# A change to a kernel

A Trainium2 kernel in Tile. Each change is traced through the code before it is run; then its result is given, and at the end why.

## The inputs

From the reference program:

~~~python
kernel_name = 'mk_seq_postln_d2_jaxref_r8_9fad40'
~~~

The reference program's inputs, by name, type and shape:

~~~text
L0_attn_x: float32 [32, 256, 128]
L0_attn_Wq: float32 [128, 128]
L0_attn_Wk: float32 [128, 128]
L0_attn_Wv: float32 [128, 128]
L0_attn_Wp: float32 [128, 128]
L0_attn_bp: float32 [128]
L0_attn_rel_embed: float32 [256, 128]
L0_ffn_router_w: float32 [128, 14]
L0_ffn_rms_w: float32 [14, 128]
L0_ffn_w1: float32 [14, 128, 256]
L0_ffn_w2: float32 [14, 256, 128]
L0_ffn_rms_w_s: float32 [2, 128]
L0_ffn_w1_s: float32 [2, 128, 256]
L0_ffn_w2_s: float32 [2, 256, 128]
L1_attn_ln1_g: float32 [128]
L1_attn_ln1_b: float32 [128]
L1_attn_Wk: float32 [128, 128]
L1_attn_Wv: float32 [128, 128]
L1_attn_Wr: float32 [128, 128]
L1_attn_Wo: float32 [128, 128]
L1_attn_time_decay: float32 [128]
L1_attn_time_first: float32 [128]
L1_attn_mix_k: float32 [128]
L1_attn_mix_v: float32 [128]
L1_attn_mix_r: float32 [128]
L1_attn_ln2_g: float32 [128]
L1_attn_ln2_b: float32 [128]
L1_attn_Wfk: float32 [128, 512]
L1_attn_Wfv: float32 [512, 128]
L1_attn_Wfr: float32 [128, 128]
L1_ffn_ln1_w: float32 [128]
L1_ffn_ln1_b: float32 [128]
L1_ffn_in_proj_w: float32 [384, 128]
L1_ffn_in_proj_b: float32 [384]
L1_ffn_out_proj_w: float32 [128, 128]
L1_ffn_out_proj_b: float32 [128]
L1_ffn_ln2_w: float32 [128]
L1_ffn_ln2_b: float32 [128]
L1_ffn_router_w: float32 [8, 128]
L1_ffn_w1: float32 [8, 128, 256]
L1_ffn_w2: float32 [8, 256, 128]
~~~

## The kernel

This version passes the check below. Parts that the changes do not touch are left out, as marked.

~~~python
import math
from contextlib import ExitStack
import concourse.bass as bass
import concourse.tile as tile
from concourse import mybir
from concourse.masks import make_identity
F32 = mybir.dt.float32
AF = mybir.ActivationFunctionType
ALU = mybir.AluOpType
AX = mybir.AxisListType
PSUM = bass.MemoryType.PSUM
P = 128
B, N, D, NH, HD = 32, 256, 128, 16, 8
OCT = 4
OB = 8
NT = 16
# ... lines 17 to 23 left out
class Kernel:
    def __init__(self, ctx, tc, ins, out):
        self.ctx, self.tc, self.nc = ctx, tc, tc.nc
        self.ins, self.out = ins, out
# ... lines 28 to 38 left out
        self.rest = [
            hbm.tile([OCT, P, OB, D], F32, tag=f"rest{hf}", name=f"rest{hf}") for hf in range(2)
        ]
        self.constants()
        self.X = [
            self.cst.tile([P, NT, D], F32, tag=f"X{o}", name=f"X{o}") for o in range(OCT)
# ... lines 45 to 59 left out
    def load_x(self, o):
        src = self.ins["L0_attn_x"][OB * o : OB * (o + 1)]
# ... lines 62 to 110 left out
    def affine(self, out, in_, scale, bias):
        self.turn += 1
        if self.turn % 2:
            self.nc.scalar.activation(out, in_, AF.Identity, bias=bias, scale=scale)
        else:
            self.nc.vector.tensor_scalar(out, in_, scale, bias, ALU.mult, ALU.add)
    def col(self, name):
        ap = self.ins[name]
# ... lines 119 to 121 left out
    def row(self, name, pool=None):
        t = (pool or self.w).tile([P, D], F32, tag=f"r_{name}", name=f"r_{name}")
        self.nc.sync.dma_start(out=t, in_=self.ins[name].partition_broadcast(P))
        return t
    def mat(self, name, pool=None):
        ap = self.ins[name]
# ... lines 128 to 132 left out
    def inv_std(self, total, eps, n, scale=1.0 / D):
        sd = self.stat("sd", [n])
        self.nc.gpsimd.tensor_scalar(sd, total, scale, eps, ALU.mult, ALU.add)
# ... lines 136 to 165 left out
    def apply(self, out, x, n, mv, r):
# ... lines 167 to 169 left out
        for t in range(n):
            nc.scalar.activation(
                out[:, t, :], x[:, t, :], AF.Identity,
                bias=shift[:, t : t + 1], scale=r[:, t : t + 1],
# ... lines 174 to 186 left out
    def again(self, out, var, r, n, eps=LN_EPS, scale=1.0):
# ... lines 188 to 190 left out
        self.nc.gpsimd.tensor_scalar(v, v, scale, eps, ALU.mult, ALU.add)
# ... lines 192 to 194 left out
        for t0 in range(0, n, 4):
# ... lines 196 to 200 left out
    def softmax_small(self, out, logits, n, e):
# ... lines 202 to 206 left out
        nc.scalar.activation(out, out, AF.Exp)
# ... lines 208 to 244 left out
    def rel_attention(self):
        nc, tc = self.nc, self.tc
        U = OCT * NH
        with ExitStack() as ctx:
            wp = ctx.enter_context(tc.tile_pool(name="a_w", bufs=1))
            one = ctx.enter_context(tc.tile_pool(name="a_1", bufs=1))
            two = ctx.enter_context(tc.tile_pool(name="a_2", bufs=2))
            hbm = ctx.enter_context(
                tc.tile_pool(name="a_d", bufs=2, space=bass.MemoryType.DRAM)
            )
            rt = ctx.enter_context(tc.tile_pool(name="a_r", bufs=1))
# ... lines 256 to 278 left out
                half[:, :, :, 0, :].rearrange("p f b j -> p j f b"),
                AX.XY, ALU.add,
            )
            ke = [
                wp.tile([P, 4, N + 8], F32, tag=f"ke{hg}", name=f"ke{hg}") for hg in range(4)
            ]
            rel = self.ins["relT"].rearrange("(h d) r -> d h r", d=HD)
            for hg in range(4):
                for i in range(8):
                    nc.scalar.dma_start(
                        out=ke[hg][64 + HD * i : 64 + HD * (i + 1)],
                        in_=rel[:, 4 * hg : 4 * hg + 4, 8 - i : 8 - i + N + 8],
                    )
            pbuf, qt, vbuf = [], [], []
            for i in range(2):
                t = wp.tile([P, 2, 8 * N], F32, tag=f"qt{i}", name=f"qt{i}")
                nc.vector.memset(t, 0.0)
                qt.append(t)
                t = wp.tile([P, NT, 9 * NH + 23], F32, tag=f"v{i}", name=f"v{i}")
                nc.gpsimd.memset(t, 1.0)
                vbuf.append(t)
                t = wp.tile([P, 24 * P], F32, tag=f"pbuf{i}", name=f"pbuf{i}")
                nc.gpsimd.memset(t, 0.0)
                pbuf.append(t)
            for o in range(1, OCT):
                self.load_x(o)
            scratch = {}
            def prepare(o):
                x = self.X[o]
                qd, qpd, kd = (
                    hbm.tile([P, OB * N], F32, tag=n, name=n) for n in ("qd", "qpd", "kd")
                )
                scratch[o] = tuple(
                    t.rearrange("(h d) (b n) -> d h b n", d=HD, b=OB) for t in (qd, qpd, kd)
                )
                xt = one.tile([P, OB, N], F32, tag="xt", name="xt")
                for t0 in range(0, NT, 4):
                    ps = ps_g.tile([P, 4, P], F32, tag="g", name="ps_x")
                    for t in range(4):
                        nc.tensor.transpose(ps[:, t, :], x[:, t0 + t, :], ident)
                    b = t0 // 2
                    self.copy(
                        xt[:, b : b + 2, :], ps.rearrange("p (b f) t -> p b (f t)", f=2)
                    )
                    yield
                for w, dram in ((wq, qd), (wk, kd)):
                    s = one.tile([P, OB, N], F32, tag="st", name="st", bufs=2)
                    for b in range(0, OB, 2):
                        ps = ps_g.tile([P, 2, N], F32, tag="g", name="ps_p")
                        nc.tensor.matmul(ps, w, xt[:, b : b + 2, :], start=True, stop=True)
                        if w is wq:
                            self.copy(
                                s[:, b : b + 2, :].rearrange("p b (i t) -> p b i t", i=8),
                                ps.rearrange("p b (t i) -> p b i t", i=8),
                            )
                        else:
                            self.copy(s[:, b : b + 2, :], ps)
                        if b + 2 < OB:
                            yield
                    nc.sync.dma_start(out=dram, in_=s.rearrange("p b n -> p (b n)"))
                    if w is wq:
                        sp = one.tile([P, 8, OB, 32], F32, tag="st", name="sp", bufs=2)
                        sv = s.rearrange("p b (i t) -> p i b t", i=8)
                        nc.gpsimd.memset(sp[:, 0, :, 0:1], 0.0)
                        nc.gpsimd.tensor_copy(sp[:, 0, :, 1:32], sv[:, 7, :, 0:31])
                        nc.gpsimd.tensor_copy(sp[:, 1:8], sv[:, 0:7])
                        nc.sync.dma_start(out=qpd, in_=sp.rearrange("p i b t -> p (i b t)"))
                    yield
                v = vbuf[o % 2]
                for t0 in range(0, NT, 4):
                    ps = ps_g.tile([P, 4, D], F32, tag="g", name="ps_v")
                    for t in range(4):
                        b, f = divmod(t0 + t, 2)
                        nc.tensor.matmul(
                            ps[:, t, :], xt[:, b, P * f : P * (f + 1)], wv,
                            start=True, stop=True,
                        )
                    self.copy(
                        v[:, t0 : t0 + 4, 0 : 9 * NH].rearrange("p t (h r) -> p t h r", r=9)[
                            :, :, :, 0:HD
# ... lines 359 to 364 stand in the diff
                t = qt[hp % 2]
                hs = slice(2 * hp, 2 * hp + 2)
                tv = t.rearrange("p h (b i t) -> p h b i t", b=OB, i=8)
                for r in range(8):
                    nc.sync.dma_start(
                        out=t[HD * r : HD * (r + 1), :, N * r : N * (r + 1)], in_=q[:, hs, r, :]
                    )
                    for h2 in range(2):
                        nc.sync.dma_start(
                            out=tv[64 + HD * r : 64 + HD * (r + 1), h2, :, r, :],
                            in_=qp[:, 2 * hp + h2, r, :].rearrange("d (b t) -> d b t", t=32),
                        )
            def load_keys(o, hg):
                k = scratch[o][2]
                for b in range(OB):
                    nc.sync.dma_start(
                        out=ke[hg][HD * b : HD * (b + 1), :, 0:N],
                        in_=k[:, 4 * hg : 4 * hg + 4, b, :],
                    )
            class Scores:
                pass
            def begin(u):
                s = Scores()
                s.o, s.h = divmod(u, NH)
                s.bank = [
                    ps_sc.tile([P, 512], F32, tag=f"sc{i}", name=f"sc{i}") for i in range(5)
                ]
                s.at, s.seen = {}, set()
                for i, gs in enumerate(self.SPANS):
                    off = 0
                    for g in gs:
                        s.at[g] = (i, off)
                        off += 16 * (g + 1)
                s.nb = two.tile([P, 16], F32, tag="nb", name="nb", bufs=3)
                s.prob = pbuf[u % 2]
                return s
            def term(s, rows, g, f):
                i, off = s.at[g]
                w = 16 * (g + 1)
                t = 2 * g + f
                r = slice(64 * rows, 64 * rows + 64)
                lhs = qt[(s.h // 2) % 2][r, s.h % 2].rearrange("p (m t) -> p m t", t=32)[:, :, t]
                first = 248 - 8 * t if rows else 0
                rhs = ke[s.h // 4][r, s.h % 4, first : first + w]
                key = (i, f)
                done = (rows, g, f)
                nc.tensor.matmul(
                    s.bank[i][64 * f : 64 * f + 64, off : off + w], lhs, rhs,
                    start=key not in s.seen,
                    stop=(1 - rows, g, f) in s.seen,
                    skip_group_check=True,
                )
                s.seen.add(key)
                s.seen.add(done)
            def sweep(s, odd):
                for g in (14, 12, 0, 2, 10, 8, 6, 4):
                    for f in range(2):
                        term(s, 0, g + odd, f)
                        term(s, 1, g + 1 - odd, f)
            def soften(s):
                for i, gs in enumerate(self.SPANS):
                    for g in gs:
                        w = 16 * (g + 1)
                        off = s.at[g][1]
                        pr = s.prob[:, self.p_off(g) : self.p_off(g) + w]
                        nb = s.nb[:, g : g + 1]
                        nc.vector.tensor_tensor_reduce(
# ... lines 432 to 438 stand in the diff
                    for k in range(4):
                        g, jb = (s0 + k, 0) if s0 + k < 16 else (s0 + k - 8, 1)
                        at = self.p_off(g) + P * jb
                        nc.tensor.transpose(ps[:, k, :], s.prob[:, at : at + P], ident)
                    self.copy(s.pt[:, s0 : s0 + 4, :], ps)
            def attend(s):
                v = vbuf[s.o % 2]
                ptv = s.pt.rearrange("p s (f b i) -> p (s f) b i", f=2, b=OB)
                av = ps_g.tile([P, 2, N], F32, tag="g", name="av")
                for bh in range(2):
                    for f in range(2):
                        for bl in range(4):
                            b = 4 * bh + bl
                            nc.tensor.matmul(
                                av[32 * bl : 32 * bl + 32, bh, P * f :],
                                v[:, 2 * b + f, 9 * s.h : 9 * s.h + 32],
                                ptv[:, 32 * f : (32 if f == 0 else 48), b, :],
                                start=(f == 0), stop=(f == 1),
                            )
                s.av = two.tile([P, 4, P], F32, tag="avs", name="avs")
                self.copy(s.av, av.rearrange("p b (f t) -> p (b f) t", f=2))
                if s.o == 1 and s.h < 2 * ZERO:
                    zero = two.tile([P, P], F32, tag="zero", name="zero")
                    nc.vector.tensor_tensor(zero, s.av[:, 0], s.av[:, 0], ALU.is_lt)
                    self.zero_slots(s.h, zero)
            outs = {}
            def combine(s):
                if s.h == 0:
                    outs[s.o] = two.tile([P, NT, D], F32, tag="o", name="o")
                ps = ps_g.tile([P, 4, P], F32, tag="g", name="ps_c")
                for k in range(4):
                    nc.tensor.transpose(ps[:, k, :], s.av[:, k, :], ident)
                pv = ps.rearrange("p k (b r) -> p (k b) r", r=32)
                rc = two.tile([P, NT], F32, tag="rc", name="rc")
                nc.vector.reciprocal(rc, pv[:, :, HD])
                nc.vector.tensor_tensor(
                    outs[s.o][:, :, HD * s.h : HD * (s.h + 1)], pv[:, :, 0:HD],
                    bc(rc.unsqueeze(2), [P, NT, HD]), ALU.mult,
                )
            def project(o):
                x = self.X[o]
                xv = x.rearrange("p (a b f) c -> p a f b c", a=2, f=2)
                nc.gpsimd.tensor_add(x, x, bc(bp.unsqueeze(1), [P, NT, D]))
                for k in range(4):
                    ps = ps_g.tile([P, 4, P], F32, tag="g", name="ps_o")
                    for b in range(4):
                        nc.tensor.transpose(ps[:, b, :], outs[o][:, 4 * k + b, :], ident)
                    ot = two.tile([P, 4, P], F32, tag="ot", name="ot")
                    self.copy(ot, ps)
                    yield
                    ps = ps_g.tile([P, 4, D], F32, tag="g", name="ps_w")
                    for b in range(4):
                        nc.tensor.matmul(ps[:, b, :], ot[:, b, :], wo, start=True, stop=True)
                    xk = xv[:, k // 2, k % 2]
                    nc.vector.tensor_tensor(xk, xk, ps, ALU.add)
                    yield
                sq = one.tile([P, NT, D], F32, tag="st", name="sq", bufs=2)
# ... lines 496 to 502 stand in the diff
                    yield from self.route0(
# ... lines 504 to 509 stand in the diff
                    ]
                    used = [0, 0]
                    def tile(tag, shape):
                        n = math.prod(shape[1:])
                        i = 0 if used[0] + n <= NT * D else 1
                        ap = room[i][0 : shape[0], used[i] : used[i] + n]
                        used[i] += n
                        assert used[i] <= NT * D
                        if len(shape) == 3:
                            ap = ap.rearrange("p (a b) -> p a b", b=shape[2])
# ... lines 520 to 526 stand in the diff
                load_keys(0, hg)
            load_queries(0, 0)
            load_queries(0, 1)
            work = []
            def background(n):
                while n > 0 and work:
                    steps = work.pop(0)
                    try:
                        next(steps)
                    except StopIteration:
                        continue
                    work.append(steps)
                    n -= 1
# ... lines 540 to 545 stand in the diff
                    if prev is not None:
                        prev.pt = one.tile([P, 24, P], F32, tag="pt", name="pt")
                    if s is not None:
                        sweep(s, 1)
                    if two_back is not None:
                        combine(two_back)
                        if two_back.h == NH - 1:
                            work.append(finish(two_back.o))
# ... lines 554 to 561 stand in the diff
                        prev = None
# ... lines 563 to 572 stand in the diff
                        if s.h % 2 == 1 and o1 < OCT:
                            load_queries(o1, hp)
                        if s.o + 1 < OCT and s.h >= 13:
                            for hg in {13: (0, 1), 14: (2,), 15: (3,)}[s.h]:
                                load_keys(s.o + 1, hg)
                    one_back, two_back = s, prev
                background(1000)
                for _ in sends[0]:
                    pass
    def load_weights(self):
        nc = self.nc
        self.w = self.ctx.enter_context(self.tc.tile_pool(name="w", bufs=1))
        w, ins = self.w, self.ins
        self.scale2 = w.tile([P, B * N // P], F32, tag="scale2", name="scale2")
        self.rms = w.tile([P, 16], F32, tag="rms", name="rms")
        nc.sync.dma_start(out=self.rms[:, 0:14], in_=ins["rmsT"])
        nc.sync.dma_start(out=self.rms[:, 14:16], in_=ins["rmssT"])
        self.r_mats = {
            n: self.mat(f"L1_attn_{n}") for n in ("Wk", "Wv", "Wr", "Wo", "Wfk", "Wfr")
        }
        self.wfv = w.tile([P, 4, D], F32, tag="wfv", name="wfv")
        nc.sync.dma_start(
            out=self.wfv, in_=ins["L1_attn_Wfv"].rearrange("(k p) e -> p k e", p=P)
        )
        self.r_cols = {
            n: self.col(f"L1_attn_{n}")
            for n in (
                "ln1_g", "ln1_b", "ln2_g", "ln2_b", "time_decay", "time_first",
                "mix_k", "mix_v", "mix_r",
            )
        }
        self.f_cols = {n: self.col(f"L1_ffn_{n}") for n in ("ln1_w", "ln1_b", "ln2_w", "ln2_b")}
        self.f_bias = w.tile([P, 3], F32, tag="f_bias", name="f_bias")
        nc.sync.dma_start(
            out=self.f_bias, in_=ins["L1_ffn_in_proj_b"].rearrange("(k p) -> p k", p=P)
        )
        self.in_proj = self.mat("inT")
        self.out_proj = self.mat("outT")
        self.router1 = self.mat("router1T")
    def experts(self, pools, xt, acc, gates, w1, w2, n_gated, n_plain, func):
        nc = self.nc
        ps_h, ps_y, work = pools
        def up(e):
            parts = []
            for c in range(2):
                ps = ps_h.tile([P, 512], F32, tag="h", name="ps_h")
                nc.tensor.matmul(
                    ps, w1[:, e, P * c : P * (c + 1)], xt, start=True, stop=True
                )
                a = work.tile([P, 512], F32, tag="hid", name="hid", bufs=6)
                nc.scalar.activation(a, ps, func)
                parts.append(a)
            return parts
        def down(e, parts):
            y = ps_y.tile([P, 4, D], F32, tag="y", name="ps_y")
            for t in range(4):
                for c in range(2):
                    nc.tensor.matmul(
                        y[:, t, :], parts[c][:, P * t : P * (t + 1)], w2[:, e, c, :],
                        start=(c == 0), stop=(c == 1),
                    )
            if e >= n_gated:
                nc.vector.tensor_tensor(acc, acc, y, ALU.add)
                return
            for t in range(4):
                nc.vector.scalar_tensor_tensor(
                    acc[:, t, :], y[:, t, :], gates[:, t, e : e + 1], acc[:, t, :],
                    ALU.mult, ALU.add,
                )
        last = None
        for e in range(n_gated + n_plain):
            parts = up(e)
            if last is not None:
                down(*last)
            last = (e, parts)
            yield True
        down(*last)
    @staticmethod
    def tile_count(e, T=HALF):
        return -(-((2 * P * T + e * (P - 1)) // P) // 4) * 4
# ... lines 653 to 681 left out
        T, tiles = HALF, self.tile_count(e)
# ... lines 683 to 699 left out
    def slots(self, consts, tile, ps_pool, tag, s, e, where, expert):
        nc = self.nc
        T = s[0].shape[1]
        tiles = self.tile_count(e, T)
# ... lines 704 to 707 left out
        yield True
# ... lines 709 to 712 left out
        before = ps_pool.tile([P, T, e], F32, tag=tag, name="ps_before")
        nc.tensor.matmul(before, tri, both, start=True, stop=True)
# ... lines 715 to 727 left out
        last = tile("d_last", [P, e])
        nc.vector.tensor_tensor_scan(last, ones[:, 0:e], count, 0.0, ALU.mult, ALU.add)
        first = tile("d_first", [P, e])
        nc.vector.tensor_tensor(first, last, count, ALU.subtract)
# ... lines 732 to 735 left out
        slot = tile("d_slot", [P, 2, T])
# ... lines 737 to 742 left out
        nc.vector.tensor_tensor(
            ends, bc(last[0:1].unsqueeze(1), shape), bc(number.unsqueeze(2), shape), ALU.is_le
# ... lines 745 to 749 left out
    def scatter(self, rows, src, where, tiles, done):
        nc, tc = self.nc, self.tc
        for n, t in enumerate(tiles):
            for k in range(2):
# ... lines 754 to 757 left out
                for other in done:
                    tc.declare_no_dep(i.ins, other.ins, reason="no two tokens share a slot")
                done.append(i)
# ... lines 761 to 767 left out
    ):
        nc, tc = self.nc, self.tc
        ps_t, ps_h, ps_y, work = pools
# ... lines 771 to 774 left out
        def load():
            g = next(numbers, None)
            if g is None:
                return False
            x = work.tile([P, 4, P], F32, tag="sx", name="sx", bufs=4)
            i = nc.sync.dma_start(out=x, in_=part(rows, g))
            for s in sent:
                tc.add_manual_dep(
                    i.ins, s.ins.name,
                    mybir.DependencyInfo(
                        mybir.DependencyClass.Sync, mybir.DependencyReason.DATA
                    ),
                    reason="rows come in any order",
                )
            loaded.append(x)
            return True
        def turned():
# ... lines 792 to 795 left out
            xt = work.tile([P, 4, P], F32, tag="sxt", name="sxt", bufs=2)
            put(xt, ps)
            return xt
        def fetch(g):
            if g == groups:
                return None
            _, at = nc.values_load_multi_w_load_instructions(
                expert[0:1, 4 * g : 4 * g + 4], engines=[mybir.EngineType.PE, fetcher.engine],
                min_val=0, max_val=512 * (e - 1),
                skip_runtime_bounds_check_because="a minimum with the last expert is taken",
            )
            w1 = []
            for t in range(4):
                w1.append(work.tile([P, 256], F32, tag="w1t", name="w1t", bufs=10))
                src = wf[:, bass.ds(at[t], 256)]
                if fetcher is nc.scalar:
                    nc.scalar.copy(w1[t], src)
                else:
                    nc.vector.tensor_copy(w1[t], src)
            return at, w1
        def up(w1, xt):
            parts = []
            for t2 in range(0, 4, 2):
                ps = ps_h.tile([P, 2, 2, P], F32, tag="h", name="ps_sh")
                for t in range(2):
                    for c in range(2):
                        nc.tensor.matmul(
                            ps[:, t, c, :], w1[t2 + t][:, P * c : P * (c + 1)],
                            xt[:, t2 + t, :], start=True, stop=True,
                        )
                h = work.tile([P, 4, P], F32, tag="shid", name="shid", bufs=4)
                nc.scalar.activation(h.rearrange("p (t c) n -> p t c n", t=2), ps, func)
                parts.append(h)
            return parts
        def down(g, at, parts):
            y = ps_y.tile([P, 4, D], F32, tag="y", name="ps_sy")
            for t in range(4):
                for c in range(2):
                    nc.tensor.matmul(
                        y[:, t, :], parts[t // 2][:, 2 * (t % 2) + c, :],
                        wf[:, bass.ds(at[t] + (256 + P * c), P)],
                        start=(c == 0), stop=(c == 1),
                    )
            ys = work.tile([P, 4, D], F32, tag="sy", name="sy", bufs=2)
            copy(ys, y)
            nc.sync.dma_start(out=part(results, g), in_=ys)
        def run(ahead=None):
            while len(loaded) < 3:
                load()
            xt, last = turned(), None
            here, later = fetch(0), fetch(1)
            for g in range(groups):
                at, w1 = here
                parts = up(w1, xt)
                here, later = later, fetch(min(g + 2, groups))
                if not load() and ahead is not None:
                    ahead()
                if g + 1 < groups:
                    xt = turned()
                if last is not None:
                    down(g - 1, *last)
                last = at, parts
                if between is not None:
                    between(g)
            down(groups - 1, *last)
        return load, run
    def route0(self, o, work, turned, ps_pool, tag):
        nc, E = self.nc, 14
        x, ts = self.X[o], slice(NT * o, NT * (o + 1))
        half = slice(NT * (o % 2), NT * (o % 2 + 1))
        lgs = work.tile([P, NT, E], F32, tag="lgs", name="lgs")
        xt = None
        for t0 in range(0, NT + 4, 4):
            if xt is not None:
                lg = ps_pool.tile([P, 4, E], F32, tag=tag, name="ps_lg")
                for t in range(4):
                    nc.tensor.matmul(lg[:, t], xt[:, t], self.router0, start=True, stop=True)
                nc.vector.tensor_copy(lgs[:, t0 - 4 : t0], lg)
            if t0 < NT:
                ps = ps_pool.tile([P, 4, P], F32, tag=tag, name="ps_rt")
                for t in range(4):
                    nc.tensor.transpose(ps[:, t], x[:, t0 + t], self.ident)
                xt = turned()
                self.copy(xt, ps)
                yield True
        self.softmax_small(lgs, lgs, NT, E)
        yield True
        gs = [g[:, ts] for g in self.gate0]
        self.choose(lgs, self.irev14, NT, E, [k[:, half] for k in self.chosen0], gs)
        total = self.stat("gs", [NT])
        nc.vector.tensor_tensor(total, gs[0], gs[1], ALU.add)
        nc.vector.tensor_scalar(total, total, 1e-9, None, ALU.add)
        rg = self.stat("gr", [NT])
        nc.vector.reciprocal(rg, total)
        for g in gs:
            nc.vector.tensor_tensor(g, g, rg, ALU.mult)
        yield True
    def slots0_of(self, a, consts, tile, ps_pool, tag):
# ... lines 894 to 906 stand in the diff
    def moe0(self):
        nc, tc, ins = self.nc, self.tc, self.ins
        E = 14
        gate, wheres = self.gate0, self.where0
        self.late_ctx = self.ctx.enter_context(ExitStack())
        kp = self.late_ctx.enter_context(tc.tile_pool(name="m_k", bufs=1))
        def big(name):
            return kp.tile([P, NT, D], F32, tag="big", name=name, bufs=4)
        def collect(o):
            x, t0 = self.X[o], NT * (o % 2)
            def add(k, t, y):
                nc.vector.scalar_tensor_tensor(
                    x[:, t, :], y, gate[k][:, NT * o + t : NT * o + t + 1],
                    x[:, t, :], ALU.mult, ALU.add,
                )
            waiting = []
            for k in range(2):
                y = big(f"y{k}")
                for t in range(0, NT, 2):
                    here = []
                    for u in range(t, t + 2):
                        self.gather(
                            y[:, u], self.slots0[o // 2][1],
                            wheres[o // 2][:, k, t0 + u : t0 + u + 1],
                        )
                        here.append((k, u, y[:, u]))
                    for w in waiting:
                        add(*w)
                    waiting = here
                    yield
            for w in waiting:
                add(*w)
            self.again(self.scale1[:, NT * o : NT * (o + 1)], *self.norm_tiles(x, x, NT, o < 2), NT)
            yield
        with ExitStack() as ctx:
            wp = ctx.enter_context(tc.tile_pool(name="m_w", bufs=1))
            work = ctx.enter_context(tc.tile_pool(name="m_2", bufs=2))
            ps_t = ctx.enter_context(tc.tile_pool(name="m_t", bufs=3, space=PSUM))
            ps_h = ctx.enter_context(tc.tile_pool(name="m_h", bufs=3, space=PSUM))
            ps_y = ctx.enter_context(tc.tile_pool(name="m_y", bufs=2, space=PSUM))
            w = wp.tile([P, E, 512], F32, tag="w", name="w")
            w1 = wp.tile([P, 2, 256], F32, tag="w1", name="w1")
            w2 = wp.tile([P, 2, 2, D], F32, tag="w2", name="w2")
            for e in range(2):
                nc.sync.dma_start(out=w1[:, e, :], in_=ins["L0_ffn_w1_s"][e])
                nc.sync.dma_start(
                    out=w2[:, e], in_=ins["L0_ffn_w2_s"][e].rearrange("(k p) d -> p k d", p=P)
                )
                nc.gpsimd.tensor_scalar(
                    w1[:, e, :], w1[:, e, :], self.rms[:, 14 + e : 15 + e], None, ALU.mult
                )
            def load_routed():
                for e in range(E):
                    nc.sync.dma_start(out=w[:, e, 0:256], in_=ins["L0_ffn_w1"][e])
                    nc.sync.dma_start(
                        out=w[:, e, 256:512].rearrange("p (k d) -> p k d", d=D),
                        in_=ins["L0_ffn_w2"][e].rearrange("(k p) d -> p k d", p=P),
                    )
                    nc.gpsimd.tensor_scalar(
                        w[:, e, 0:256], w[:, e, 0:256], self.rms[:, e : e + 1], None, ALU.mult
                    )
            xhts = {}
            def turn(o):
                xh = big(f"xh{o}")
                r = self.rms0[:, NT * o : NT * (o + 1)]
                nc.gpsimd.tensor_mul(xh, self.X[o], bc(r.unsqueeze(2), [P, NT, D]))
                xht = xhts[o] = work.tile([P, NT, P], F32, tag="xht", name="xht")
                self.transposes(ps_t, "t", xh, lambda t0, ps: self.copy(xht[:, t0 : t0 + 4], ps))
            def shared(o):
                for t0 in range(0, NT, 4):
                    for _ in self.experts(
                        (ps_h, ps_y, work),
                        xhts[o][:, t0 : t0 + 4].rearrange("p t n -> p (t n)"),
                        self.X[o][:, t0 : t0 + 4], None, w1, w2, 0, 2, AF.Silu,
                    ):
                        pass
            def routed(a):
                put, copy = ((nc.vector.tensor_copy, self.copy), (nc.scalar.copy, nc.scalar.copy))[a]
                with tc.manual_schedule(engines={mybir.EngineType.PE}):
                    self.sorted_experts(
                        (ps_t, ps_h, ps_y, work), *self.slots0[a], self.expert0[a], w, E,
# ... lines 988 to 990 left out
            for _ in self.route0(
                3, work, lambda: work.tile([P, 4, P], F32, tag="sxt", name="rxt"), ps_t, "t"
# ... lines 993 to 998 left out
            for _ in self.send0(1, work):
# ... lines 1000 to 1013 left out
    def rwkv(self):
        nc, tc = self.nc, self.tc
        UB, UT = 4, 8
        with ExitStack() as ctx:
            wp = ctx.enter_context(tc.tile_pool(name="r_w", bufs=1))
            two = ctx.enter_context(tc.tile_pool(name="r_2", bufs=2))
            ps_t = ctx.enter_context(tc.tile_pool(name="r_t", bufs=2, space=PSUM))
# ... lines 1021 to 1037 left out
            nc.scalar.activation(ed, c["time_decay"], AF.Exp)
            ew1 = wp.tile([P, 1], F32, tag="ew1", name="ew1")
            nc.scalar.activation(ew1, ed, AF.Exp, scale=-1.0)
# ... lines 1041 to 1048 left out
            for n in ("xn", "yn"):
                nt[n] = []
                for i in range(2):
                    t = wp.tile([P, UB, N + 1], F32, tag=f"{n}{i}", name=f"{n}{i}")
                    nc.gpsimd.memset(t[:, :, 0:1], 0.0)
                    nt[n].append(t)
            def turned(i, which, h, g, b):
                out = nt[which][i % 2]
                def put(t0, ps):
                    u = t0 // 2
                    nc.scalar.activation(
                        out[:, u : u + 2, 1:],
                        ps.rearrange("p (b f) t -> p b (f t)", f=2), AF.Identity,
                        bias=b, scale=g,
# ... lines 1063 to 1072 left out
            for i in range(B // UB):
                q = Unit()
                q.i, q.x = i, tokens(i)
                units.append(q)
# ... lines 1077 to 1089 left out
            def time_mix(q):
# ... lines 1091 to 1093 left out
                for u in range(0, UB, 2):
                    ps = mixdot(q, "k", u)
                    nc.scalar.activation(ek[:, u : u + 2, 1:], ps[:, :, 1:], AF.Exp)
                    nc.scalar.activation(
                        ek[:, u : u + 2, 0:1], ps[:, :, 0:1], AF.Exp, bias=c["time_first"]
# ... lines 1099 to 1108 left out
                for u in range(0, UB, 2):
                    ps = mixdot(q, "r", u)
                    nc.scalar.activation(rr[:, u : u + 2, :], ps, AF.Tanh, scale=0.5)
# ... lines 1112 to 1140 left out
            def channel_mix(q):
# ... lines 1142 to 1144 left out
                for t0 in range(0, UT, 4):
# ... lines 1146 to 1152 left out
                    nc.scalar.activation(gate[:, t0 : t0 + 4], ps, AF.Tanh, scale=0.5)
                kks = []
                for u in range(0, UB, 2):
# ... lines 1156 to 1166 left out
                    kks.append(kk)
# ... lines 1168 to 1181 left out
            def late(n):
                for _ in range(n):
                    if self.late and next(self.late[0], "end") == "end":
# ... lines 1185 to 1208 left out
    def seq_attention(self):
        nc, tc, ins = self.nc, self.tc, self.ins
        S = 32
        GP = 16
        full = [P, GP, 4, S]
        keep = self.ctx.enter_context(tc.tile_pool(name="keep", bufs=1))
        self.w1w2 = keep.tile([P, 8, 512], F32, tag="w1w2", name="w1w2")
        for e in range(8):
            nc.sync.dma_start(out=self.w1w2[:, e, 0:256], in_=ins["L1_ffn_w1"][e])
            nc.sync.dma_start(
                out=self.w1w2[:, e, 256:512].rearrange("p (k d) -> p k d", d=D),
                in_=ins["L1_ffn_w2"][e].rearrange("(k p) d -> p k d", p=P),
            )
        self.out_bias = keep.tile([1, D], F32, tag="out_bias", name="out_bias")
        nc.sync.dma_start(
            out=self.out_bias, in_=ins["L1_ffn_out_proj_b"].rearrange("(o c) -> o c", o=1)
# ... lines 1225 to 1229 left out
        self.chunks = [
            self.chunk(keep, 0, 0, range(OCT)), self.chunk(keep, 1, 1, range(OCT - 1)),
            self.chunk(keep, 2, 1, range(OCT - 1, OCT)),
        ]
        self.at = [keep.tile([P, P, S], F32, tag=f"at{hf}", name=f"at{hf}") for hf in range(2)]
        with ExitStack() as ctx:
            wp = ctx.enter_context(tc.tile_pool(name="s_w", bufs=1))
            one = ctx.enter_context(tc.tile_pool(name="s_1", bufs=1))
            two = ctx.enter_context(tc.tile_pool(name="s_2", bufs=2))
            ps_a = ctx.enter_context(tc.tile_pool(name="s_a", bufs=2, space=PSUM))
# ... lines 1240 to 1247 left out
            for i in range(2):
# ... lines 1249 to 1254 left out
                vts.append(vt)
# ... lines 1256 to 1259 left out
            def normed(hf, o):
                ht = self.at[hf]
                x = self.X[o].rearrange("p (b f) c -> p b f c", f=2)[:, :, hf, :]
                scale = self.scale2[:, NT * o : NT * (o + 1)].rearrange("p (b f) -> p b f", f=2)
                h = two.tile([P, OB, D], F32, tag="lnh", name="lnh")
                nc.gpsimd.tensor_mul(h, x, bc(scale[:, :, hf].unsqueeze(2), [P, OB, D]))
# ... lines 1266 to 1276 left out
            def project(hf, n0, vt):
                q = Group()
                q.hf, q.n0, q.vt = hf, n0, vt
                ht = self.at[hf][:, n0 : n0 + GP, :]
                for j in range(2):
# ... lines 1282 to 1285 left out
                    if j == 0:
                        q.qt = two.tile([P, GP, S], F32, tag="qt", name="qt", bufs=3)
                        nc.scalar.activation(q.qt, ps, AF.Identity, bias=self.f_bias[:, 0:1])
                        continue
                    q.km = two.tile(full, F32, tag="km", name="km", bufs=3)
                    for h4 in range(4):
                        nc.scalar.activation(
                            q.km[:, :, h4, :], ps, AF.Identity,
                            bias=mqb[:, h4 : h4 + 1], scale=mq[:, h4 : h4 + 1],
# ... lines 1295 to 1306 left out
            def probabilities(q, pss):
# ... lines 1308 to 1317 left out
                nc.scalar.activation(scf, scf, AF.Exp)
            def values(q):
                ht = self.at[q.hf][:, q.n0 : q.n0 + GP, :]
# ... lines 1321 to 1357 left out
            def turned(q, tok):
# ... lines 1359 to 1361 left out
                nc.scalar.activation(
                    self.at[q.hf][:, q.n0 : q.n0 + GP, :].rearrange("p (a j) s -> p j a s", j=4),
                    ps.rearrange("p j (a s) -> p j a s", s=S),
                    AF.Identity, bias=self.f_bias[:, 2:3],
# ... lines 1366 to 1370 left out
            steps = self.routing(first, two, one, ps_a, "a", "lnh", 1)
            sends = self.sending(first, 5)
            with tc.manual_schedule(engines={mybir.EngineType.PE}):
                for o in range(OCT):
                    normed(0, o)
                for i in range(-2, len(todo) + 2):
# ... lines 1377 to 1381 left out
                    if i > half + 1:
                        next(steps, None)
                    if 1 <= i < 1 + OCT:
# ... lines 1385 to 1391 left out
                    if i > half:
                        if next(steps, None) is None:
                            with tc.issue_after(last_sub.ins):
                                next(sends, None)
                    if i - 1 in groups:
                        done[i - 1] = attend(groups[i - 1])
                for _ in steps:
                    pass
        self.sends = sends
# ... lines 1401 to 1407 left out
        t0 = (0, HALF, HALF + 3 * OB)[a]
# ... lines 1409 to 1420 left out
    def routing(self, q, work, one, ps_pool, tag, ztag, hbufs):
# ... lines 1422 to 1424 left out
        def enter(k):
            o = q.octets[k]
            x = self.tokens(o, hf)
            z = zs[k] = work.tile([P, OB, D], F32, tag=ztag, name="z")
            for t0 in range(0, OB, 4):
# ... lines 1430 to 1434 left out
                for t in range(4):
                    nc.tensor.matmul(
                        ps[:, t, :], self.at[hf][:, :, OB * o + t0 + t], self.out_proj,
# ... lines 1438 to 1444 left out
            else:
                rest = work.tile([P, OB, D], F32, tag="rest", name="rest", bufs=1)
# ... lines 1447 to 1451 left out
        def turn(k):
            h2 = h2s[k] = work.tile([P, OB, P], F32, tag="h2", name="h2", bufs=hbufs)
# ... lines 1454 to 1468 left out
        for k in range(n + 2):
# ... lines 1470 to 1475 left out
            yield True
# ... lines 1477 to 1483 left out
        else:
            yield True
            yield True
# ... lines 1487 to 1490 left out
        yield True
    def sending(self, q, tiles):
        done, todo = q.sent, list(range(q.T))
        while todo:
# ... lines 1495 to 1500 left out
            yield True
# ... lines 1502 to 1504 left out
    def last_norm(self, work, o, hf):
        x = self.tokens(o, hf)
        y = work.tile([P, OB, D], F32, tag="last", name="last")
# ... lines 1508 to 1516 left out
    def collecting(self, q, work):
        nc = self.nc
        waiting = []
        def add(k, i, y):
            t = self.tokens(q.octets[i // OB], q.hf)[:, i % OB, :]
            nc.vector.scalar_tensor_tensor(
                t, y, q.gate[k][:, i : i + 1], t, ALU.mult, ALU.add
            )
        for j, o in enumerate(q.octets):
            y = work.tile([P, OB, 2, D], F32, tag="gy", name="gy")
            for b in range(OB):
                i = OB * j + b
                here = []
                for k in range(2):
                    self.gather(y[:, b, k], self.slots0[q.a][1], q.where[:, k, i : i + 1])
                    here.append((k, i, y[:, b, k]))
# ... lines 1533 to 1535 left out
                if b == 0 and j > 0:
                    store = self.last_norm(work, q.octets[j - 1], q.hf)
                if b == 5 and j > 0:
                    store()
                yield True
        for w in waiting:
            add(*w)
        store = self.last_norm(work, q.octets[-1], q.hf)
        yield True
        store()
        yield True
    def moe1(self):
        nc, tc = self.nc, self.tc
        with ExitStack() as ctx:
            one = ctx.enter_context(tc.tile_pool(name="l_1", bufs=1))
            two = ctx.enter_context(tc.tile_pool(name="l_2", bufs=2))
            ps_t = ctx.enter_context(tc.tile_pool(name="l_t", bufs=3, space=PSUM))
            ps_h = ctx.enter_context(tc.tile_pool(name="l_h", bufs=3, space=PSUM))
            ps_y = ctx.enter_context(tc.tile_pool(name="l_y", bufs=2, space=PSUM))
# ... lines 1555 to 1562 left out
            def by_scalar(xt, ps):
                nc.scalar.activation(
                    xt, ps, AF.Identity, bias=c["ln2_b"], scale=c["ln2_w"]
# ... lines 1566 to 1568 left out
            def take(steps, n=1):
                return [next(steps, None) for _ in range(n)][-1]
# ... lines 1571 to 1573 left out
            with tc.manual_schedule(engines={mybir.EngineType.PE, mybir.EngineType.SP}):
                for _ in range(len(second.octets) + 3):
                    take(routing2)
                    with tc.issue_after(self.last_power.ins):
                        take(self.sends)
                with tc.issue_after(self.last_power.ins):
                    for _ in self.sends:
                        pass
                def beside_first(g):
# ... lines 1583 to 1588 left out
                    if g > 2:
                        with tc.issue_after(self.last_power.ins):
# ... lines 1591 to 1601 left out
                for steps in (routing2, sending2, routing3):
                    for _ in steps:
# ... lines 1604 to 1624 left out
def build(tc, ins, out):
    with ExitStack() as ctx:
        k = Kernel(ctx, tc, ins, out)
# ... lines 1628 to 1641 left out
def program(arrays, make=build):
    import concourse.bacc as bacc
    nc = bacc.Bacc("TRN2", target_bir_lowering=False, num_devices=1)
    ins = {
# ... lines 1646 to 1649 left out
    with tile.TileContext(nc) as tc:
        make(tc, ins, out)
# ... lines 1652 to 1658 left out
~~~

## The check

Each version is built for the chip and then run in the instruction-level simulator with its race detector on. The run must end, and the outputs must be finite and agree with the reference within bounds. A version can fail by a data race, a semaphore race, a deadlock, NaN or inf, wrong values, a read of memory that it has not written, or a refusal by the build. The simulator fills memory that was never written with NaN and refuses most reads of bytes that still belong to an earlier tile. Tile gives a tile its slot at its first write; tiles of one tag take their slots in the order in which the code first writes them, while other ready work may be reordered; a deadlock over slots is found when the kernel is built.

## Change 1, to the kernel above

~~~diff
--- before.py
+++ after.py
@@ -359,6 +359,8 @@
                         ],
                         ps.rearrange("p t (h d) -> p t h d", d=HD),
                     )
+                    if t0 + 4 == NT:
+                        prepared.add(o)
                     yield
             def load_queries(o, hp):
                 q, qp, _ = scratch[o]
@@ -432,7 +434,8 @@
                             out=pr, in0=s.bank[i][:, off : off + w], in1=mask[:, N - w : N],
                             scale=-QS, scalar=3e38, op0=ALU.add, op1=ALU.min, accum_out=nb,
                         )
-                        nc.scalar.activation(pr, pr, AF.Exp, bias=nb, scale=-1.0)
+                        last = nc.scalar.activation(pr, pr, AF.Exp, bias=nb, scale=-1.0)
+                return last
             def turn(s, groups):
                 for s0 in groups:
                     ps = ps_g.tile([P, 4, P], F32, tag="g", name="ps_t")
@@ -496,7 +499,7 @@
                 v, r = self.normalize(x, x, sq, NT)
                 self.again(self.rms0[:, NT * o : NT * (o + 1)], v, r, NT, RMS_EPS, 1.0 / D)
                 yield
-            sends = []
+            sends, prepared = [], set()
             def finish(o):
                 yield from project(o)
                 if o < 3:
@@ -504,6 +507,8 @@
                         o, rt, lambda: two.tile([P, 4, P], F32, tag="ot", name="rxt"), ps_g, "g"
                     )
                 if o == 1:
+                    while OCT - 1 not in prepared:
+                        yield
                     room = [
                         one.tile([P, NT * D], F32, tag="xt", name="room"),
                         one.tile([P, NT * D], F32, tag="st", name="room", bufs=2),
@@ -520,7 +525,7 @@
                         return ap
                     consts = self.slot_constants(tile, 14)
                     yield from self.slots0_of(0, consts, tile, ps_g, "g")
-                    sends.append(self.send0(0, rt))
+                    sends.append(self.send0(0, rt, lambda: weighed))
             for _ in prepare(0):
                 pass
             for hg in range(4):
@@ -540,6 +545,7 @@
             one_back, two_back = Scores(), None
             one_back.o, one_back.h, one_back.prob = 0, None, pbuf[1]
             with tc.manual_schedule(engines={mybir.EngineType.PE}):
+                weighed = None
                 for u in range(U + 2):
                     s = begin(u) if u < U else None
                     prev = one_back
@@ -554,8 +560,9 @@
                     if prev is not None:
                         turn(prev, (12, 20, 8, 16, 4, 0))
                     if s is not None:
+                        background(1)
                         sweep(s, 0)
-                        soften(s)
+                        weighed = soften(s)
                     if prev is not None and prev.h is not None:
                         attend(prev)
                     else:
@@ -563,10 +570,9 @@
                     if s is not None:
                         if s.h == 1 and s.o + 1 < OCT:
                             work.append(prepare(s.o + 1))
-                        background(3 if s.o == 2 else 2)
-                        if sends:
-                            next(sends[0], None)
-                            next(sends[0], None)
+                        background(2 if s.o == 2 else 1)
+                        for steps in sends * 2:
+                            next(steps, None)
                         o1, hp = s.o, s.h // 2 + 2
                         if hp >= NH // 2:
                             o1, hp = o1 + 1, hp - NH // 2
@@ -894,13 +900,21 @@
         return self.slots(
             consts, tile, ps_pool, tag, self.chosen0, 14, self.where0[a], self.expert0[a]
         )
-    def send0(self, a, work):
+    def send0(self, a, work, behind=None):
         for t in range(HALF):
             n = HALF * a + t
             xs = work.tile([P, 1, D], F32, tag="xs", name="xs", bufs=4)
-            self.nc.gpsimd.tensor_scalar(
+            i = self.nc.gpsimd.tensor_scalar(
                 xs[:, 0], self.X[n // NT][:, n % NT], self.rms0[:, n : n + 1], None, ALU.mult
             )
+            if behind is not None:
+                self.tc.add_manual_dep(
+                    i.ins, behind().ins.name,
+                    mybir.DependencyInfo(
+                        mybir.DependencyClass.Sync, mybir.DependencyReason.DATA
+                    ),
+                    reason="transfers go out a few at a time",
+                )
             where = self.where0[a]
             self.scatter(self.slots0[a][0], xs, where[:, :, t : t + 1], [0], self.sent0[a])
             yield True
~~~

### Trace

1. The hunks, in diff order.
 - `prepare`: on the last `v` group it runs `prepared.add(o)` just before the last yield. Python state only.
 - `soften`: binds and returns its last Exp activation.
 - - `sends, prepared = [], set()`: one new name, `prepared`.
 - `finish(1)`: spins with `while OCT - 1 not in prepared: yield` before taking `room` (tags `xt` and `st`).
 - `send0` gets `lambda: weighed`.
 - `weighed = None` before the unit loop.
 - The unit loop: `background(1)` before `sweep(s, 0)`; `weighed = soften(s)`.
 - After attend: `background(2 if s.o == 2 else 1)` in place of 3 or 2; `for steps in sends * 2`.
 - `send0`: optional manual Sync dependency from the gpsimd multiply to `behind()`. Tag `xs`, gpsimd to scalar.

2. Names first. `prepare` closes over `prepared`, which is assigned before `for _ in prepare(0)` runs. `finish` and the lambda read `prepared` and `weighed` late; `weighed` is assigned before the loop. `soften` always reaches its activation if SPANS is non-empty, and `begin` fills `s.at` from the same SPANS. SPANS itself is left out. These names resolve.

3. The manual dependency. The `send0` that gets the lambda runs only after `sends.append`, inside a later `next(steps, None)`, or in the final drain `for _ in sends[0]`. By then `weighed` is an activation already issued in program order, so the edge points backwards from Pool to an older ACT instruction. No cycle comes from that edge by itself.

4. `for steps in sends * 2` with one generator gives two `next` calls, as the two removed lines did. With an empty list it does nothing. Equivalent.

5. The step budget. `background(n)` pops a generator, runs one step, appends it and counts it: `work.append(steps)` then `n -= 1`. An idle yield of `finish(1)` therefore costs a whole step. Question: does `prepare(o + 1)` still reach its DRAM writes before the loads that read them?

6. Yields in `prepare`. The `xt` loop gives 4. For `wq`, `if b + 2 < OB: yield` fires at b = 0, 2, 4, and the final `yield` follows the stores, so step 8 issues the writes of `qd` and `qpd`. For `wk`, step 12 issues `nc.sync.dma_start(out=dram, ...)` into `kd`. Steps 13 to 16 write `v`. The readers: at odd h, `load_queries(o1, hp)` crosses to the next octet at h = 13, since 13 // 2 + 2 = 8 = NH // 2. `load_keys(s.o + 1, hg)` runs at h = 13 for hg 0 and 1, at 14 for 2, at 15 for 3. So twelve steps are required by the end of the background calls of h = 13.

7. Yields in `finish`. `project` gives 4 × 2 + 1 = 9. `route0` gives 4 + 1 + 1 = 6. That makes 15 for octets 0, 1, 2. `finish(o)` is appended when `two_back.h == NH - 1`, which is u = 16(o + 1) + 1, so h = 1 of the next octet, before the first `background(1)`. `prepare` of the octet after is appended later in the same unit.

8. Octet 0: `prepare(1)` alone gets 1 step at h = 1 and 2 per unit afterwards, so 12 are passed by h = 7. No trouble there.

9. Octet 1, u = 17: `background(1)` gives finish(0) step 1. Then work is [finish0, prepare2] and the next single step goes to finish0 again. From h = 2 each unit gives prepare2 one step and finish0 one step. At h = 13 prepare2 takes step 12, in the call before `sweep`. `kd` is written just before `load_keys(2, ...)` in program order. It fits with nothing to spare. Its `v` ends at u = 32 with step 16, and the first attend of octet 2 is at u = 33.

10. Octet 2 has three steps per unit. u = 33: finish1, then finish1 and prepare3. Units h = 2 to 13 give 36 steps shared by two, so prepare3 has its 16 well before h = 13. finish1 passes its 15 real steps in the same stretch and enters the spin, as `prepared` holds only 0, 1, 2 and perhaps 3. It cannot leave until prepare(7) adds 7, and prepare(7) is created at octet 6.

11. Octet 3, with finish1 still in `work`. u = 48: idle steps only. u = 49: finish2 is appended, work = [f1, f2]. `background(1)` runs f1 idle, giving [f2, f1]. prepare4 is appended: [f2, f1, p4]. `background(1)` runs f2, giving [f1, p4, f2]. Two steps per unit follow:
 - h = 2: f1, p4 step 1.
 - h = 3: f2, f1.
 - h = 4: p4 step 2, f2.
 - h = 5 to 7: p4 steps 3 and 4.
 - h = 8 to 10: steps 5 and 6.
 - h = 11 to 13: steps 7 and 8; step 8 falls in the first call of h = 13.
 finish2 has used 9 of its 15 steps, so it still holds its share and does not retire.

12. At h = 13 prepare4 has done 8 steps. `qd` and `qpd` of octet 4 are written by step 8, so `load_queries(4, 0)` finds them. `load_keys(4, 0)` and `load_keys(4, 1)` run now and read `scratch[4][2]`, the `kd` tile whose only writer is step 12. At h = 14 prepare4 is at step 9, and at h = 15 still at 9; `load_keys(4, 2)` and `load_keys(4, 3)` also come before the write. The reads of all four groups precede the first write in program order. Dependencies follow the traced order, so no wait can put that write first.

13. What those reads see. `hbm` is a DRAM pool. At the read, `kd` of octet 4 was never written. Whether the builder reports it itself, or lets it become a wait that cannot end, is not visible in the printed lines. The Trainium skill does not say.

14. Could another line make up the steps? The `background` calls are the two in the loop and `background(1000)` after it. None sits between. `prepare(0)` alone is drained directly. So nothing closes the gap.

15. Remaining places, briefly. prepare4 reaches step 10 at u = 64 and cannot write `v` for octet 4 before `attend` at u = 65, so octet 4 would also use octet 2's values from `vbuf[0]`. Later octets are starved by the same spin. These come after the key loads.

16. Weighing. The starved `prepare(4)` is a fixed count in Python, 8 steps against 12 needed, on every schedule. The first thing met is the load of `kd` of octet 4 before anything wrote that tile. The forecast is a read of memory that was not written; a slot deadlock found at build is the lesser alternative, and wrong values lie behind both.

Verdict before the run: it reads memory that it has not written, or goes out of bounds (chance of passing: 5 in 100).

### Result

The version passed the check.

## Why change 1 passed

A near version deadlocked:

~~~text
DeadlockException: Deadlock detected!
Tile room_8625 (needed by I-8627, InstMemset from kernel.py::686) is waiting for a slot of tag 'xt' of pool 'a_1' (bufs=1); all of that tag's slots are held by xt_6797.
If the tiles on a line above must be live at the same time, raise bufs= for their tag or give some of them another tag.
  line 1666, in kernel: nc = program(arrays)
  line 1660, in program: with tile.TileContext(nc) as tc:
~~~

From that version to this one:

~~~diff
--- before.py
+++ after.py
@@ -360,4 +360,6 @@
                         ps.rearrange("p t (h d) -> p t h d", d=HD),
                     )
+                    if t0 + 4 == NT:
+                        prepared.add(o)
                     yield
             def load_queries(o, hp):
@@ -498,5 +500,5 @@
                 self.again(self.rms0[:, NT * o : NT * (o + 1)], v, r, NT, RMS_EPS, 1.0 / D)
                 yield
-            sends = []
+            sends, prepared = [], set()
             def finish(o):
                 yield from project(o)
@@ -506,4 +508,6 @@
                     )
                 if o == 1:
+                    while OCT - 1 not in prepared:
+                        yield
                     room = [
                         one.tile([P, NT * D], F32, tag="xt", name="room"),
~~~

`OCT = 4`, so the gate waits for `prepare(3)`, created at u = 33, which reaches its own end without `finish(1)`.

Moving one step in front of `sweep(s, 0)` changes the rotation. At u = 33 finish1 gets two steps and prepare3 one; then they alternate, finish1 first, three steps per unit. finish1 has 15 yields before `room`, so its 16th call is the 27th later step, at h = 10. prepare3 has then done 14 of 16 steps: two `v` groups reading `xt` are still to be issued.

Without the gate, `room` asks there for tag `xt`, bufs=1. The near message says that: `room_8625` waits while `xt_6797` holds the slot. Likely a matmul that needs `room` stood in the fixed PE order ahead of prepare3's last matmuls; the message does not name that pair.

With `while OCT - 1 not in prepared: yield`, steps 27 and 29 are idle, step 30 (h = 11) adds 3 after the last `xt` matmul is issued, and step 31 takes `room`. The rule that fits the message and the code: on an engine whose order is fixed, as PE is here, the old tile's readers must be issued before work that waits for its slot.

The kernel before the change ran `background(3 ...)` in one call; there prepare3 had done 15 steps at finish1's 16th call, with the last one next, ahead of finish1's 17th. The `room` tiles were thus asked for before the last `xt` reader was issued, and that version passed: `slots` yields before its first printed matmul.

On a chip. No chip run of this version is shown, and a pass in the simulator leaves that open.

The trace in hindsight. Step 10 went wrong: "It cannot leave until prepare(7) adds 7, and prepare(7) is created at octet 6." It took eight octets without checking the constant; `OCT = 4` is printed, and `OCT - 1` is 3. Step 10 itself had counted that prepare3 ends well before h = 13, so its own numbers release the spin.

The conclusions of steps 11 to 15 fall with it. At u = 49 `if s.h == 1 and s.o + 1 < OCT:` is false, so no prepare4 exists; the guards `o1 < OCT` and `s.o + 1 < OCT` block `load_queries` and `load_keys` for octet 4, and U = 64 ends the units there. The missing `kd` write and the stale `vbuf` of step 15 are not in the passing version. Step 16 rests on them.

Steps 6 to 9 hold on recount. No step asked why the gate was needed: the `xt` slot shared by `room` and prepare3 was listed in step 1 and never traced.

To carry over. When a change re-times generators that share a single-slot tag, put the printed loop constants into the schedule first, then check that the old tile's last reader is issued before any work in the same fixed engine order that needs the new tile.
